# A change to a kernel

A Trainium2 kernel in Tile. Each change is traced through the code before it is run; then its result is given, and at the end why.

## The inputs

The reference program's inputs, by name, type and shape:

~~~text
x: float32 [16, 192, 64, 64]
L0_conv_m0: float32 [192, 3, 1]
L0_conv_m1: float32 [192, 3, 3]
L0_conv_m2: float32 [192, 3, 3]
L0_conv_m3: float32 [192, 1, 3]
L0_conv_b0: float32 [192, 3, 1]
L0_conv_b1: float32 [192, 3, 1]
L0_conv_b2: float32 [192, 3, 1]
L0_conv_b3: float32 [192, 1, 1]
L0_conv_f0: float32 [192, 3, 1]
L0_conv_f1: float32 [192, 3, 1]
L0_conv_f2: float32 [192, 3, 1]
L1_conv_W: float32 [192, 960]
L1_conv_b: float32 [192]
L2_conv_x_proj_weight: float32 [4, 38, 192]
L2_conv_dt_projs_weight: float32 [4, 192, 6]
L2_conv_dt_projs_bias: float32 [4, 192]
L2_conv_A_logs: float32 [768, 16]
L2_conv_Ds: float32 [768]
L3_conv_w3: float32 [192, 1, 3, 3]
L3_conv_w5: float32 [192, 1, 5, 5]
L3_conv_wh: float32 [192, 1, 1, 7]
L3_conv_wv: float32 [192, 1, 7, 1]
L3_conv_pw: float32 [192, 192]
L3_conv_gamma: float32 [192]
L3_conv_beta: float32 [192]
~~~

## The kernel

This version passes the check below. Parts that the changes do not touch are left out, as marked.

~~~python
from contextlib import ExitStack
import numpy as np
import concourse.bass as bass
import concourse.tile as tile
from concourse import mybir
from concourse.bass import ds
from concourse.masks import make_identity
from concourse._compat import with_exitstack
F32 = mybir.dt.float32
BF16 = mybir.dt.bfloat16
AF = mybir.ActivationFunctionType
ALU = mybir.AluOpType
AX = mybir.AxisListType
PSUM = bass.MemoryType.PSUM
DRAM = bass.MemoryType.DRAM
P = 128
C = 192
NT = 3
HW = 64
L = HW * HW
BLOCKS = [(0, 0), (1, 0), (0, 1), (1, 1), (2, 1), (1, 2), (2, 2)]
INTO = [[(n, ji) for n, (ji, jo) in enumerate(BLOCKS) if jo == j] for j in range(NT)]
NG = 6
GR = 96
K, N, R = 4, 16, 6
LC = 1024
NC_ = L // LC
ORDER = (1, 3, 0, 2)
RD = 2 * R
# ... lines 30 to 33 left out
    def __init__(self, tc, engine):
        self._tc, self._engine = tc, engine
# ... lines 36 to 40 left out
class _Engines:
    def __init__(self, tc, in_order):
        nc = tc.nc
        of = (lambda e: _InOrder(tc, e)) if in_order else (lambda e: e)
        self.pe, self.act, self.dve = of(nc.tensor), of(nc.scalar), of(nc.vector)
        self.gps, self.sp = of(nc.gpsimd), of(nc.sync)
        self._in_order, self._table = in_order, None
    def table(self, *names):
        if self._in_order and self._table not in names:
            self._table = names[0]
            self.act.preload_act_table_set(names[0])
TANH = "exp_and_others"
LN = "natural_log_exp_and_others"
SIGMOID = "sigmoid_and_others"
@with_exitstack
def conv_preact_kernel(ctx: ExitStack, tc: tile.TileContext, a: dict):
# ... lines 57 to 59 left out
    npair = x_in.shape[0]
    def row_tiles(ap):
        return ap.rearrange("(j p) l -> p j l", p=P)
    dram = ctx.enter_context(tc.tile_pool(name="dram", bufs=1, space=DRAM))
    x1_d = dram.tile([NT * P, L], F32, name="x1_d")
    x3_d = dram.tile([npair, NT * P, L], F32, name="x3_d")
# ... lines 66 to 73 stand in the diff
    BP = 96
    pick = const.tile([BP, 2 * N], BF16, name="pick")
    pick_mix = const.tile([BP, N, 2, 64], BF16, name="pick_mix")
    for part in range(3):
        rows = slice(32 * part, 32 * part + 32)
        nc.vector.tensor_copy(pick[rows, :], ident[rows, rows])
# ... lines 80 to 84 left out
    def load(name, shape, pool=const):
        t = pool.tile(shape, F32, name="t_" + name, tag="t_" + name)
        nc.sync.dma_start(out=t, in_=a[name])
        return t
    grp = load("grp", [P, len(BLOCKS), P])
    dtw = load("dtw", [RD, K, NT, P])
# ... lines 91 to 94 left out
    wc = const.tile([P, NT, 7, 7], F32, name="wc")
    one_c = const.tile([P, 1], F32, name="one_c")
    minus_c = const.tile([P, 1], F32, name="minus_c")
# ... lines 98 to 107 stand in the diff
    def exp_and_ln():
        tc.keep_in_program_order(nc.scalar.preload_act_table_set("natural_log_exp_and_others"))
    def softplus(o, v, pool, shape, bias=0.0):
        rows = shape[0]
        e = pool.tile([P] + shape[1:], F32, name="sp_e", tag="sp_e")[:rows]
        w1 = pool.tile([P] + shape[1:], F32, name="sp_w", tag="sp_w")[:rows]
        ln = pool.tile([P] + shape[1:], F32, name="sp_l", tag="sp_l")[:rows]
        nc.scalar.activation(e, v, AF.Abs, bias=bias)
        nc.scalar.activation(o, v, AF.Relu, bias=bias)
        nc.scalar.activation(e, e, AF.Exp, scale=-1.0)
        nc.scalar.activation(ln, e, AF.Ln, bias=1.0)
        nc.vector.tensor_scalar(w1, e, 1.0, -1.0, ALU.add, ALU.add)
        nc.gpsimd.tensor_tensor(e, e, w1, ALU.subtract)
        nc.gpsimd.tensor_tensor(ln, ln, e, ALU.add)
        nc.gpsimd.tensor_tensor(o, o, ln, ALU.add)
    exp_and_ln()
    nc.scalar.activation(a_neg, a_neg, AF.Exp)
    nc.vector.tensor_scalar(a_neg, a_neg, -1.0, None, ALU.mult)
    with tc.tile_pool(name="prep", bufs=1) as prep, tc.tile_pool(
        name="prep_ps", bufs=2, space=PSUM
    ) as pps:
        m0 = load("m0", [P, 2 * NG, GR], prep)
        m12 = load("m12", [GR, 2, NG, GR], prep)
# ... lines 131 to 148 stand in the diff
            w12.rearrange("p i g m -> p (i g) m"),
            mask12.unsqueeze(1).to_broadcast([GR, 2 * NG, GR]),
            ALU.mult,
        )
        nc.vector.tensor_tensor(
# ... lines 154 to 181 stand in the diff
        w7x1 = load("w7x1", [P, NT, 7], prep)
        nc.vector.memset(wc, 0.0)
        nc.vector.tensor_copy(wc[:, :, 1:6, 1:6], w5x5)
# ... lines 185 to 188 left out
        ):
            nc.vector.tensor_tensor(part, part, w, ALU.add)
    class Made:
        def __init__(self, n):
            def d(name, shape, dtype=F32):
                return dram.tile(shape, dtype, name=f"{name}{n}")
            self.x2 = d("x2_d", [NT * P, L])
            self.b = d("b_d", [P, L])
            self.c = d("c_d", [P, L])
            self.dt = d("dt_d", [K * RD, L])
            self.bp = d("bp_d", [K, BP, L], BF16)
            self.cp = d("cp_d", [2 * 2 * N, L])
            self.gm = const.tile([P, NT], F32, name=f"gm{n}")
            self.rstd = const.tile([P, NT], F32, name=f"rstd{n}")
    sets = [Made(n) for n in range(2)]
    def image(ap):
        return ap.rearrange("p (h w) -> p h w", w=HW)
    def columns(ap):
        return ap.rearrange("p (h w) -> p w h", w=HW)
    def normalise(eng, o, v, gm, rstd, j):
        eng.tensor_scalar(o, v, gm[:, j : j + 1], rstd[:, j : j + 1], ALU.subtract, ALU.mult)
# ... lines 210 to 215 stand in the diff
        d2 = stat.tile([P, NT], F32, name="d2", tag="d2")
        half = stat.tile([P, NT], F32, name="half", tag="half")
        E.dve.memset(half, -0.5)
        for j in range(NT):
# ... lines 220 to 226 stand in the diff
                        s[:, jo : jo + 1],
                        grp[:, b, :],
                        src[:, ji : ji + 1],
                        start=(n == 0),
                        stop=(n == len(INTO[jo]) - 1),
                    )
                yield
            return s[:, :NT]
        s = yield from mean_of(mean)
        E.dve.tensor_scalar(gm, s, 1.0 / 6.0, None, ALU.mult)
        E.dve.tensor_tensor(d2, mean, gm, ALU.subtract)
        E.dve.tensor_tensor(d2, d2, d2, ALU.mult)
        E.dve.tensor_tensor(d2, d2, mv[:, :, 1], ALU.add)
        s = yield from mean_of(d2)
        E.dve.tensor_scalar(d2, s, 1.0 / 6.0, 1e-5, ALU.mult, ALU.add)
        E.gps.tensor_tensor(rstd, d2, half, ALU.pow)
    def front(i, o, E, ps, deep):
        with tc.tile_pool(name="f_st", bufs=1) as stat:
# ... lines 245 to 249 left out
                def load(u):
                    if u < 4 * NT:
                        j, c = divmod(u, 4)
                        got[u] = pool.tile([P, 1024], F32, name="f0x")
                        E.sp.dma_start(
                            out=got[u], in_=row_tiles(x_in[i])[:, j, 1024 * c : 1024 * c + 1024]
                        )
# ... lines 257 to 266 left out
            yield from group_norm(E, sts[0], stat, ps, gms[0], rstds[0])
            yield
            yield from layer0(i, E, ps, deep, sts[1], gms[0], rstds[0])
            yield from group_norm(E, sts[1], stat, ps, gms[1], rstds[1])
            yield
            yield from layer1(o, E, ps, deep, sts[2], gms[1], rstds[1])
            yield from group_norm(E, sts[2], stat, ps, o.gm, o.rstd)
            yield
            yield from project(o, E, ps)
            yield from split(o, E)
# ... lines 277 to 294 stand in the diff
                        j, c = divmod(ci, 8)
                        xs[ci] = xk.tile([P, 512], F32, name="l0_x", tag=f"l0_x{no}")
# ... lines 297 to 337 stand in the diff
                    E.dve.bn_stats(st[:, j, c, :], x)
                    E.sp.dma_start(out=row_tiles(x1_d)[:, j, 512 * c : 512 * c + 512], in_=x)
                def advance():
# ... lines 341 to 408 stand in the diff
            name="l1r", bufs=6
        ) as rk:
            w1 = w_.tile([P, len(BLOCKS), 5, P], F32, name="w1s")
            E.sp.dma_start(out=w1, in_=a["w1"])
            xps, xrs, after = {}, {}, []
            def rows(c):
                return max(8 * c - 1, 0), min(8 * c + 9, HW)
            def load(c):
                if c < 8:
                    r0, r1 = rows(c)
                    xp = xps[c] = xk.tile([P, NT, 10, 66], F32, name="l1_xp")
                    E.gps.memset(xp[:, :, :, 0:1], 0.0)
                    E.gps.memset(xp[:, :, :, 65:66], 0.0)
                    if c == 0:
                        E.gps.memset(xp[:, :, 0, 1:65], 0.0)
                    if c == 7:
                        E.gps.memset(xp[:, :, 9, 1:65], 0.0)
                    for j in range(NT):
                        E.sp.dma_start(
                            out=xp[:, j, r0 - 8 * c + 1 : r1 - 8 * c + 1, 1:65],
                            in_=image(row_tiles(x1_d)[:, j, HW * r0 : HW * r1]),
                        )
# ... lines 431 to 437 left out
            def norm(c, j):
                if c < 8:
                    r0, r1 = rows(c)
                    v = xps[c][:, j, r0 - 8 * c + 1 : r1 - 8 * c + 1, 1:65]
                    normalise(E.gps, v, v, gm, rstd, j)
            def done(c, jo, p):
# ... lines 444 to 447 left out
                E.sp.dma_start(out=row_tiles(o.x2)[:, jo, 512 * c : 512 * c + 512], in_=x)
            def advance():
                for g in list(after):
                    if next(g, after) is after:
                        after.remove(g)
# ... lines 453 to 455 left out
            for j in range(NT):
                norm(0, j)
                yield
# ... lines 459 to 465 stand in the diff
                            E.pe.matmul(
                                p,
                                w1[:, b, s, :],
# ... lines 469 to 474 left out
                            if at == 4:
                                load(c + 1)
                            if at == 8:
# ... lines 478 to 484 stand in the diff
                yield
                advance()
            yield
    def project(o, E, ps):
        with tc.tile_pool(name="pjw", bufs=1) as w_, tc.tile_pool(name="pjx", bufs=2) as xk:
            less = w_.tile([P, NT], F32, name="less")
            E.dve.tensor_scalar(less, o.gm, -1.0, None, ALU.mult)
            proj = w_.tile([P, NT, 2 * P + K * RD], F32, name="projs")
            E.sp.dma_start(out=proj, in_=a["proj"])
            xns = {}
            def load(c):
                if c < 8:
                    xns[c] = xk.tile([P, NT, 512], F32, name="pj_x")
                    for j in range(NT):
                        E.sp.dma_start(
                            out=xns[c][:, j, :],
                            in_=row_tiles(o.x2)[:, j, 512 * c : 512 * c + 512],
                        )
            load(0)
            yield
            for c in range(8):
                load(c + 1)
# ... lines 507 to 520 stand in the diff
            yield
    def split(o, E):
        with tc.tile_pool(name="sp1", bufs=1) as one, tc.tile_pool(name="sp2", bufs=2) as two:
            nat = one.tile([P, L], F32, name="nat")
            E.sp.dma_start(out=nat[0:64, :], in_=o.b[0:64, :])
            E.sp.dma_start(out=nat[64:128, :], in_=o.c[0:64, :])
            bts = {}
            def load(m):
                if m < NC_:
                    bts[m] = two.tile([P, LC], F32, name="bt")
                    E.sp.dma_start(out=bts[m][64:128, :], in_=o.b[64:128, LC * m : LC * m + LC])
# ... lines 532 to 534 left out
            for m in range(NC_):
                load(m + 1)
                cs = slice(LC * m, LC * m + LC)
# ... lines 538 to 555 left out
    def scans(i, o, st3, nxt):
        E = _Engines(tc, True)
        with ExitStack() as es:
            def pool(name, bufs, **kw):
                return es.enter_context(tc.tile_pool(name=name, bufs=bufs, **kw))
            one = pool("l2one", 1)
            two = pool("l2two", 2)
            hp = pool("l2h", 6)
            cp = pool("l2c", 4)
# ... lines 565 to 571 stand in the diff
                for k in range(K):
                    for m in range(NC_):
# ... lines 574 to 580 stand in the diff
                return v[:, at // HW : (at + n) // HW, :]
            def load_bp(t):
                if t < T:
                    j, k, at, first = todo[t]
                    bps[t] = two.tile([BP, LC], BF16, name="bp")
                    E.sp.dma_start(out=bps[t], in_=o.bp[k, :, at : at + LC])
            def load_dt(t):
                if t < T:
                    j, k, at, first = todo[t]
                    dts[t] = two.tile([RD, LC], F32, name="dt")
                    src = o.dt[RD * k : RD * k + RD, :]
                    if k % 2 == 0:
                        E.sp.dma_start(out=dts[t], in_=src[:, at : at + LC])
                    else:
                        w0 = at // HW
# ... lines 596 to 606 left out
            def load_xc(t):
                if t < T and todo[t][1] == 0:
                    j, k, at, first = todo[t]
                    xcs[t] = two.tile([P, LC], F32, name="xc")
                    E.sp.dma_start(out=xcs[t], in_=row_tiles(o.x2)[:, j, at : at + LC])
            def skip_xc(t):
                if t < T and todo[t][1] == 0:
                    j, k, at, first = todo[t]
# ... lines 615 to 617 left out
            def load_c(s):
                t, n = divmod(s, N)
                j, k, at, first = todo[t]
                cb = cbs[s] = cp.tile([P, LC], F32, name="cb")
                src, row = (o.c, 64 + 16 * k) if k % 2 == 0 else (o.cp, 16 * (k - 1))
                for b, rows in {
                    0: ((0, slice(0, P)),),
                    1: ((0, slice(0, 64)), (1, slice(64, P))),
                    2: ((1, slice(0, P)),),
                }[j]:
                    r = row + N * b + n
                    E.sp.dma_start(
# ... lines 630 to 663 stand in the diff
                E.act.activation(w1, e, AF.Identity, bias=one_c)
                yield
                E.act.activation(w1, w1, AF.Identity, bias=minus_c)
                yield
                E.table(LN)
                E.act.activation(ln, e, AF.Ln, bias=1.0)
                yield
                E.gps.tensor_tensor(e, e, w1, ALU.subtract)
                yield
                E.gps.tensor_tensor(ln, ln, e, ALU.add)
                yield
                E.gps.tensor_tensor(delta, delta, ln, ALU.add)
                yield
# ... lines 677 to 683 stand in the diff
                dA = dAs[s] = two.tile([P, LC], F32, name="dA")
                E.table(TANH, LN)
                E.act.activation(dA, made[t][0], AF.Exp, scale=a_neg[:, k, j, n : n + 1])
            def spread(s):
                t, n = divmod(s, N)
                j, k, at, first = todo[t]
                pbt = pbs[s] = pb.tile([P, LC], F32, name="pbt")
# ... lines 691 to 695 left out
                for c in range(LC // 512):
                    cs = slice(512 * c, 512 * c + 512)
                    E.pe.matmul(pbt[:, cs], w, bps[t][:, cs], start=True, stop=True)
            def scan(s):
                t, n = divmod(s, N)
                j, k, at, first = todo[t]
                if (j, k) not in state:
                    state[j, k] = sp_.tile([P, N], F32, name="state")
# ... lines 704 to 714 left out
            def add_up(s):
# ... lines 716 to 719 left out
                    ysum[t] = py.tile([P, LC], F32, name="ysum")
# ... lines 721 to 728 left out
                for c in range(LC // 512):
                    cs = slice(512 * c, 512 * c + 512)
                    E.pe.matmul(ysum[t][:, cs], ident, h[:, cs], start=False, stop=(n == N - 1))
                if n == N - 1:
                    E.act.copy(seq(X, k, at, LC), image(ysum[t]))
            def finish(j):
                E.sp.dma_start(out=row_tiles(x3_d[i])[:, j, :], in_=X)
                for c in range(8):
                    E.dve.bn_stats(st3[:, j, c, :], X[:, 512 * c : 512 * c + 512])
                    yield
            load_xn(0)
            load_dt(0)
            load_bp(0)
            load_dt(1)
# ... lines 743 to 749 stand in the diff
                load_c(s)
                decay(s)
# ... lines 752 to 757 stand in the diff
                j, k, at, first = todo[t]
                if s + 2 < total:
                    load_c(s + 2)
# ... lines 761 to 763 left out
                if n == 4:
                    load_xc(t + 1)
                scan(s)
# ... lines 767 to 776 stand in the diff
                    load_xn(j + 1)
                if (t + 1) % (K * NC_) == 0 and n == 5:
                    norm_xn(j + 1)
                if n == 12:
# ... lines 781 to 794 stand in the diff
                for _ in g:
                    pass
    def layer3(i, st3):
        E = _Engines(tc, False)
        with tc.tile_pool(name="l3s", bufs=1) as stat, tc.tile_pool(name="l3x", bufs=1) as xk, tc.tile_pool(
            name="l3w", bufs=1
        ) as w_, tc.tile_pool(name="l3", bufs=2) as wk, tc.tile_pool(
            name="l3_pt", bufs=2, space=PSUM
        ) as pt, tc.tile_pool(name="l3_pz", bufs=4, space=PSUM) as pz:
            S = HW + 6
            xp = xk.tile([P, NT, S, S], F32, name="xp")
            inside = slice(3, 3 + HW)
            for j in range(NT):
                nc.sync.dma_start(
                    out=xp[:, j, inside, inside], in_=image(row_tiles(x3_d[i])[:, j, :])
                )
            pw = load("pw", [P, len(BLOCKS), P], w_)
            diag = w_.tile([P, NT, PE_TAPS, P], F32, name="diag")
            for edge in (slice(0, 3), slice(3 + HW, S)):
# ... lines 814 to 816 left out
            for j in range(NT):
                for t, (ty, tx) in enumerate(TAPS[:PE_TAPS]):
                    nc.gpsimd.tensor_scalar(
                        diag[:, j, t, :], ident, wc[:, j, ty, tx : tx + 1], None, ALU.mult
# ... lines 821 to 827 stand in the diff
                normalise(nc.vector, v, v, gm, rstd, j)
            zst = stat.tile([P, NT, 8, 6], F32, name="zst")
            for c in range(4):
                ys = []
                for j in range(NT):
                    ps = pt.tile([P, 1024], F32, name="l3_p")
                    for h in range(2):
                        for t, (ty, tx) in enumerate(TAPS[:PE_TAPS]):
                            r0 = 16 * c + 8 * h + ty
                            nc.tensor.matmul(
                                ps[:, 512 * h : 512 * h + 512],
# ... lines 839 to 844 left out
                    before = ps
# ... lines 846 to 857 left out
                for jo in range(NT):
                    z = wk.tile([P, 1024], F32, name="z")
                    for h in range(2):
                        ps = pz.tile([P, 512], F32, name="zp", tag="ps")
# ... lines 862 to 869 left out
                        nc.scalar.copy(z[:, 512 * h : 512 * h + 512], ps)
# ... lines 871 to 874 left out
            zmv = stat.tile([P, NT, 2], F32, name="zmv")
            for j in range(NT):
                nc.vector.bn_aggr(zmv[:, j, :], zst[:, j, :, :].rearrange("p c s -> p (c s)"))
            nc.sync.dma_start(out=zstat_d[i], in_=zmv.rearrange("p j s -> p (j s)"))
    def pair(i, q, more):
        with tc.tile_pool(name="st3", bufs=1) as p3:
# ... lines 881 to 888 stand in the diff
        with tc.For_i(0, looped, 2) as i:
            pair(i, 0, i + 1)
# ... lines 891 to 893 left out
    with tc.tile_pool(name="fin", bufs=1) as fin, tc.tile_pool(
        name="fin_ps", bufs=1, space=PSUM
    ) as fps:
        same = load("same", [P, NT, NT, P], fin)
# ... lines 898 to 906 left out
        scale = fin.tile([P, NT], F32, name="scale")
# ... lines 908 to 923 left out
        ps = over_images(zs[:, :, :, 0])
# ... lines 925 to 930 left out
        ps = over_images(dev)
# ... lines 932 to 936 left out
        with tc.tile_pool(name="last", bufs=2) as lp:
# ... lines 938 to 958 left out
def _groups(v):
    return np.ascontiguousarray(v.reshape(NG, 32, 3).transpose(2, 1, 0).reshape(GR, NG))
def _layout(v):
# ... lines 962 to 965 left out
    m0 = v["L0_conv_m0"].reshape(NG, 32, 3)
# ... lines 967 to 972 left out
    o["m12"] = np.zeros((GR, 2, NG, GR), f)
    o["mask12"] = np.zeros((GR, GR), f)
    for n, name in enumerate(("L0_conv_m1", "L0_conv_m2")):
# ... lines 976 to 981 left out
    o["m3"] = np.zeros((GR, NG, 32), f)
    m = v["L0_conv_m3"].reshape(NG, 32, 3)
# ... lines 984 to 990 stand in the diff
    w = v["L1_conv_W"].reshape(C, 5, C).transpose(2, 0, 1)
    o["w1"] = np.ascontiguousarray(_blocks(w).transpose(0, 1, 3, 2))
# ... lines 993 to 996 left out
    for b in range(2):
        of = slice(b * C, (b + 1) * C)
# ... lines 999 to 1020 left out
    same = (row[:, None] == row[None, :]).astype(f).reshape(NT, P, NT, P)
# ... lines 1022 to 1028 left out
    shape = arrays["in_x"].shape
# ... lines 1030 to 1040 left out
~~~

## The check

Each version is built for the chip and then run in the instruction-level simulator with its race detector on. The run must end, and the outputs must be finite and agree with the reference within bounds. A version can fail by a data race, a semaphore race, a deadlock, NaN or inf, wrong values, a read of memory that it has not written, or a refusal by the build. The simulator fills memory that was never written with NaN and refuses most reads of bytes that still belong to an earlier tile. Tile gives a tile its slot at its first write; tiles of one tag take their slots in the order in which the code first writes them, while other ready work may be reordered; a deadlock over slots is found when the kernel is built.

## Change 1, to the kernel above

~~~diff
--- before.py
+++ after.py
@@ -66,8 +66,8 @@
     z_d = dram.tile([npair, NT * P, L], F32, name="z_d")
     zstat_d = dram.tile([npair, P, NT * 2], F32, name="zstat_d")
     w0_d = dram.tile([P, 2 * NG, GR], F32, name="w0_d")
-    w12_d = dram.tile([GR, 2, NG, GR], F32, name="w12_d")
-    w3_d = dram.tile([GR, NG, 32], F32, name="w3_d")
+    wm_d = dram.tile([P, NG, 2 * GR + 32], F32, name="wm_d")
+    wt_d = dram.tile([GR, NG, GR + 64], F32, name="wt_d")
     const = ctx.enter_context(tc.tile_pool(name="const", bufs=1))
     ident = const.tile([P, P], F32, name="ident")
     make_identity(nc, ident)
@@ -98,10 +98,11 @@
     nc.vector.memset(one_c, 1.0)
     nc.vector.memset(minus_c, -1.0)
     tf = const.tile([GR, 3, NG], F32, name="tf")
-    bias0 = const.tile([GR, NG, 2], F32, name="bias0")
-    bias1 = const.tile([GR, NG, 2], F32, name="bias1")
-    bias2 = const.tile([GR, NG, 2], F32, name="bias2")
-    bias3 = const.tile([P, NT, 2], F32, name="bias3")
+    bias = const.tile([GR, 3, NG], F32, name="bias")
+    bias3 = const.tile([P, NT], F32, name="bias3")
+    side = const.tile([P, 2], F32, name="side")
+    nc.vector.memset(side[:, 0:1], -0.5)
+    nc.vector.memset(side[:, 1:2], 0.5)
     nc.vector.tensor_tensor(dsk[:, 0, :], dsk[:, 0, :], dsk[:, 1, :], ALU.add)
     nc.vector.tensor_tensor(dsk[:, 2, :], dsk[:, 2, :], dsk[:, 3, :], ALU.add)
     nc.vector.tensor_tensor(dsk[:, 0, :], dsk[:, 0, :], dsk[:, 2, :], ALU.add)
@@ -131,18 +132,15 @@
         m3 = load("m3", [GR, NG, 32], prep)
         mask0 = load("mask0", [P, 2 * NG, GR], prep)
         mask12 = load("mask12", [GR, GR], prep)
-        m0r = load("m0r", [GR, NG], prep)
         b012 = load("b012", [GR, 3, NG], prep)
         b3c = load("b3c", [P, NT], prep)
         f012 = load("f012", [GR, 3, NG], prep)
         w0 = prep.tile([P, 2 * NG, GR], F32, name="w0")
         w12 = prep.tile([GR, 2, NG, GR], F32, name="w12")
         w3 = prep.tile([GR, NG, 32], F32, name="w3")
-        sp0 = prep.tile([GR, NG], F32, name="sp0")
         softplus(w0, m0, prep, [P, 2 * NG, GR])
         softplus(w12, m12, prep, [GR, 2, NG, GR])
         softplus(w3, m3, prep, [GR, NG, 32])
-        softplus(sp0, m0r, prep, [GR, NG])
         nc.vector.tensor_tensor(w0, w0, mask0, ALU.mult)
         nc.vector.tensor_tensor(
             w12.rearrange("p i g m -> p (i g) m"),
@@ -154,28 +152,54 @@
             w3, w3, mask12[:, 0:32].unsqueeze(1).to_broadcast([GR, NG, 32]), ALU.mult
         )
         nc.scalar.activation(tf, f012, AF.Tanh)
-        for s, off in ((0, -0.5), (1, 0.5)):
-            nc.vector.scalar_tensor_tensor(
-                bias0[:, :, s], sp0, off, b012[:, 0, :], ALU.mult, ALU.add
-            )
-        for i, (src, dst) in enumerate(((bias0, bias1), (bias1, bias2))):
+        nc.vector.tensor_copy(bias[:, 0, :], b012[:, 0, :])
+        for i in range(2):
             for g in range(NG):
-                pb = pps.tile([GR, 2], F32, name="pb", tag="pb")
-                nc.tensor.matmul(pb, w12[:, i, g, :], src[:, g, :], start=True, stop=True)
+                pb = pps.tile([GR, 1], F32, name="pb", tag="pb")
+                nc.tensor.matmul(pb, w12[:, i, g, :], bias[:, i, g : g + 1], start=True, stop=True)
                 nc.vector.tensor_scalar(
-                    dst[:, g, :], pb, b012[:, i + 1, g : g + 1], None, ALU.add
+                    bias[:, i + 1, g : g + 1], pb, b012[:, i + 1, g : g + 1], None, ALU.add
                 )
         for j in range(NT):
-            pb3 = pps.tile([P, 2], F32, name="pb3", tag="pb3")
+            pb3 = pps.tile([P, 1], F32, name="pb3", tag="pb3")
             for q in range(4):
                 g = (4 * j + q) % NG
                 nc.tensor.matmul(
-                    pb3[32 * q : 32 * q + 32, :], w3[:, g, :], bias2[:, g, :], start=True, stop=True
+                    pb3[32 * q : 32 * q + 32, :],
+                    w3[:, g, :],
+                    bias[:, 2, g : g + 1],
+                    start=True,
+                    stop=True,
                 )
-            nc.vector.tensor_scalar(bias3[:, j, :], pb3, b3c[:, j : j + 1], None, ALU.add)
+            nc.vector.tensor_scalar(bias3[:, j : j + 1], pb3, b3c[:, j : j + 1], None, ALU.add)
+        wm = prep.tile([P, NG, 2 * GR + 32], F32, name="wm")
+        wt = prep.tile([GR, NG, GR + 64], F32, name="wt")
+        def product(name, m, n, left_t, right):
+            o = prep.tile([P, P], F32, name=name, tag=name, bufs=2)[:m, :n]
+            p = pps.tile([P, P], F32, name="prod", tag="prod")[:m, :n]
+            nc.tensor.matmul(p, left_t, right, start=True, stop=True)
+            nc.vector.tensor_copy(o, p)
+            return o
+        for g in range(NG):
+            r = 32 * (g % 4)
+            w1, w2 = w12[:, 0, g, :], w12[:, 1, g, :]
+            w1_t = product("w1_t", GR, GR, w1, ident[:GR, :GR])
+            w2_t = product("w2_t", GR, GR, w2, ident[:GR, :GR])
+            into = prep.tile([GR, P], F32, name="into", tag="into", bufs=2)
+            nc.vector.tensor_scalar(into[:, :GR], ident[:GR, :GR], tf[:, 0, g : g + 1], None, ALU.mult)
+            nc.vector.tensor_copy(
+                into[:, GR:], product("w0_t", GR, 32, w0[:, g, :], ident[:, r : r + 32])
+            )
+            w23 = product("w23", GR, 32, w2_t, w3[:, g, :])
+            w12_ = product("w1w2", GR, GR, w1_t, w2)
+            w123 = product("w123", GR, 32, w1_t, w23)
+            for o, n, m in ((0, GR, w1), (GR, GR, w12_), (2 * GR, 32, w123)):
+                nc.vector.tensor_copy(wm[:, g, o : o + n], product("m", P, n, into, m))
+            for o, n, m, b in ((0, GR, w2, 1), (GR, 32, w23, 1), (GR + 32, 32, w3[:, g, :], 2)):
+                nc.vector.tensor_scalar(wt[:, g, o : o + n], m, tf[:, b, g : g + 1], None, ALU.mult)
         nc.sync.dma_start(out=w0_d, in_=w0)
-        nc.sync.dma_start(out=w12_d, in_=w12)
-        nc.sync.dma_start(out=w3_d, in_=w3)
+        nc.sync.dma_start(out=wm_d, in_=wm)
+        nc.sync.dma_start(out=wt_d, in_=wt)
         w3x3 = load("w3x3", [P, NT, 3, 3], prep)
         w5x5 = load("w5x5", [P, NT, 5, 5], prep)
         w1x7 = load("w1x7", [P, NT, 7], prep)
@@ -210,6 +234,19 @@
     def on_scalar(E, o, v, less, rstd, j):
         E.act.activation(o, v, AF.Identity, bias=less[:, j : j + 1])
         E.act.activation(o, o, AF.Copy, scale=rstd[:, j : j + 1])
+    class Banks:
+        def __init__(self, pool, many):
+            self._pool, self._kept, self._many = pool, 0, many
+        def _tile(self, name, which):
+            return self._pool.tile([P, 512], F32, name=name, tag=f"ps{which}")
+        def __call__(self, name, which=None):
+            if which is None:
+                which = self._kept = (self._kept + 1) % self._many
+            elif which % 2:
+                self._kept = which
+            return self._tile(name, which)
+        def spare(self, name):
+            return self._tile(name, 1 - self._kept)
     def group_norm(E, st, stat, ps, gm, rstd):
         mv = stat.tile([P, NT, 2], F32, name="mv", tag="mv")
         mean = stat.tile([P, NT], F32, name="mean", tag="mean")
@@ -220,7 +257,7 @@
             E.dve.bn_aggr(mv[:, j, :], st[:, j, :, :].rearrange("p c s -> p (c s)"))
         E.dve.tensor_copy(mean, mv[:, :, 0])
         def mean_of(src):
-            s = ps.tile([P, 512], F32, name="gn_sum", tag="ps")
+            s = ps("gn_sum")
             for jo in range(NT):
                 for n, (b, ji) in enumerate(INTO[jo]):
                     E.pe.matmul(
@@ -277,18 +314,17 @@
     def layer0(i, E, ps, deep, st, gm, rstd):
         with tc.tile_pool(name="l0w", bufs=1) as w_, tc.tile_pool(name="l0x", bufs=4) as xk, tc.tile_pool(
             name="l0", bufs=2
-        ) as wk:
+        ) as wk, tc.tile_pool(name="l0m", bufs=3) as mk:
             less = w_.tile([P, NT], F32, name="less")
             E.dve.tensor_scalar(less, gm, -1.0, None, ALU.mult)
             w0 = w_.tile([P, 2 * NG, GR], F32, name="w0s")
-            w12 = w_.tile([GR, 2, NG, GR], F32, name="w12s")
-            w3 = w_.tile([GR, NG, 32], F32, name="w3s")
+            wm = w_.tile([P, NG, 2 * GR + 32], F32, name="wms")
+            wt = w_.tile([GR, NG, GR + 64], F32, name="wts")
             E.sp.dma_start(out=w0, in_=w0_d)
-            E.sp.dma_start(out=w12, in_=w12_d)
-            E.sp.dma_start(out=w3, in_=w3_d)
-            biases = (bias0, bias1, bias2)
+            E.sp.dma_start(out=wm, in_=wm_d)
+            E.sp.dma_start(out=wt, in_=wt_d)
             def stream(chunks, no):
-                xs, xns, lus, tails = {}, {}, {}, []
+                xs, xms, m0s, lus, tails = {}, {}, {}, {}, []
                 def load(at):
                     if at < len(chunks):
                         ci = chunks[at]
@@ -297,41 +333,58 @@
                         E.sp.dma_start(
                             out=xs[ci], in_=row_tiles(x_in[i])[:, j, 512 * c : 512 * c + 512]
                         )
-                def norm(at):
+                def norm(at, step):
                     if at < len(chunks):
                         ci = chunks[at]
-                        xns[ci] = wk.tile([P, 512], F32, name="l0_xn", tag=f"l0_xn{no}")
-                        on_scalar(E, xns[ci], xs[ci], less, rstd, ci // 8)
-                def act(p, t, b, g):
-                    for s in range(2):
-                        t[s] = wk.tile([GR, 512], F32, name="t", tag=f"t{s}{no}")
-                        E.table(TANH, SIGMOID)
-                        E.act.activation(t[s], p[s], AF.Tanh, bias=biases[b][:, g, s : s + 1])
-                def combine(p, t, b, g):
-                    out = []
-                    for s in range(2):
-                        l = wk.tile([GR, 512], F32, name="l", tag=f"l{s}{no}")
-                        E.dve.scalar_tensor_tensor(
-                            l, t[s], tf[:, b, g : g + 1], p[s], ALU.mult, ALU.add
+                        j = ci // 8
+                        if step == 0:
+                            xms[ci] = wk.tile([P, 2, 512], F32, name="l0_xm", tag=f"l0_xm{no}")
+                            E.act.activation(
+                                xms[ci][:, 0, :], xs[ci], AF.Identity, bias=less[:, j : j + 1]
+                            )
+                        else:
+                            for s in (1, 0):
+                                E.act.activation(
+                                    xms[ci][:, s, :],
+                                    xms[ci][:, 0, :],
+                                    AF.Identity,
+                                    scale=rstd[:, j : j + 1],
+                                    bias=side[:, s : s + 1],
+                                )
+                units = [(ci, h, q) for ci in chunks for h in range(2) for q in range(4)]
+                def x_rows(u):
+                    if u < len(units):
+                        ci, h, q = units[u]
+                        m0s[u] = mk.tile([P, 2, 256], F32, name="m0", tag=f"m0{no}")
+                        E.sp.dma_start(
+                            out=m0s[u][GR:, :, :],
+                            in_=xms[ci][32 * q : 32 * q + 32, :, 256 * h : 256 * h + 256],
                         )
-                        out.append(l)
-                    return out
+                def sides(t):
+                    return t.rearrange("p (s l) -> p s l", s=2)
+                def tanh(t, p, b, g):
+                    E.table(TANH, SIGMOID)
+                    E.act.activation(t, p, AF.Tanh, bias=bias[:, b, g : g + 1])
                 def tail(ci):
                     j, c = divmod(ci, 8)
                     lu, x = lus.pop(ci), xs.pop(ci)
                     sg = wk.tile([P, 512], F32, name="sg", tag=f"sg{no}")
                     E.gps.tensor_tensor(sg, lu[:, 0, :], lu[:, 1, :], ALU.add)
                     yield
+                    yield
                     E.act.activation(sg, sg, AF.Sign)
                     yield
                     E.gps.tensor_tensor(lu, lu, sg.unsqueeze(1).to_broadcast([P, 2, 512]), ALU.mult)
+                    yield
                     yield
                     E.table(SIGMOID)
                     E.act.activation(lu, lu, AF.Sigmoid, scale=-1.0)
                     yield
                     E.gps.tensor_tensor(sg, lu[:, 1, :], lu[:, 0, :], ALU.subtract)
                     yield
+                    yield
                     E.act.activation(sg, sg, AF.Abs)
+                    yield
                     yield
                     E.dve.scalar_tensor_tensor(x, sg, 1e-6, x, ALU.max, ALU.add)
                     yield
@@ -341,68 +394,94 @@
                     for g in list(tails):
                         if next(g, tails) is tails:
                             tails.remove(g)
-                units = [(*divmod(ci, 8), q) for ci in chunks for q in range(4)]
-                def first(u):
-                    j, c, q = units[u]
-                    p0 = ps.tile([GR, 512], F32, name="p0", tag="ps")
-                    E.pe.matmul(p0, w0[:, 4 * j + q, :], xns[8 * j + c], start=True, stop=True)
-                    t = [None, None]
-                    act([p0, p0], t, 0, (4 * j + q) % NG)
-                    return [p0, p0], t
+                def close(before):
+                    if before is None:
+                        return
+                    (ci, h, q), p3, t2 = before
+                    j = ci // 8
+                    g = (4 * j + q) % NG
+                    rows = slice(32 * q, 32 * q + 32)
+                    E.pe.matmul(p3[rows, :], wt[:, g, GR + 32 :], t2, start=False, stop=True)
+                    if q == 3:
+                        if h == 0:
+                            lus[ci] = wk.tile([P, 2, 512], F32, name="lu", tag=f"lu{no}")
+                        E.act.activation(
+                            lus[ci][:, :, 256 * h : 256 * h + 256],
+                            sides(p3),
+                            AF.Identity,
+                            bias=bias3[:, j : j + 1],
+                        )
+                        if h == 1:
+                            tails.append(tail(ci))
                 load(0)
                 load(1)
-                yield
-                norm(0)
-                yield
-                p, t = first(0)
-                for u, (j, c, q) in enumerate(units):
-                    ci, g = 8 * j + c, (4 * j + q) % NG
-                    for b in range(2):
-                        yield
-                        advance()
-                        if b == 1 and q == 2:
-                            load(u // 4 + 2)
-                        if b == 1 and q == 3:
-                            norm(u // 4 + 1)
-                        l = combine(p, t, b, g)
-                        p = []
-                        for s in range(2):
-                            p1 = ps.tile([GR, 512], F32, name="p1", tag="ps")
-                            E.pe.matmul(p1, w12[:, b, g, :], l[s], start=True, stop=True)
-                            p.append(p1)
-                        t = [None, None]
-                        act(p, t, b + 1, g)
-                    yield
+                yield "l0"
+                norm(0, 0)
+                yield "l0"
+                norm(0, 1)
+                yield "l0"
+                x_rows(0)
+                x_rows(1)
+                yield "l0"
+                before, p3 = None, None
+                for u, (ci, h, q) in enumerate(units):
+                    j, at = ci // 8, u // 8
+                    g = (4 * j + q) % NG
+                    rows = slice(32 * q, 32 * q + 32)
                     advance()
-                    l = combine(p, t, 2, g)
+                    m0 = m0s.pop(u)
+                    p = ps("p", 2 * no)[:GR]
+                    E.pe.matmul(
+                        p,
+                        w0[:, 4 * j + q, :],
+                        xms[ci][:, :, 256 * h : 256 * h + 256],
+                        start=True,
+                        stop=True,
+                    )
+                    tanh(m0[:GR], sides(p), 0, g)
+                    close(before)
+                    x_rows(u + 2)
+                    yield "l0"
+                    advance()
+                    p = ps("p", 2 * no)[:GR]
+                    E.pe.matmul(p, wm[:, g, :GR], m0, start=True, stop=True)
+                    t1 = wk.tile([GR, 512], F32, name="t1", tag=f"t1{no}")
+                    tanh(t1, p, 1, g)
                     if q == 0:
-                        lus[ci] = wk.tile([P, 2, 512], F32, name="lu", tag=f"lu{no}")
-                    rows = slice(32 * q, 32 * q + 32)
-                    p3s = []
-                    for s in range(2):
-                        p3 = ps.tile([P, 512], F32, name="p3", tag="ps")
-                        E.pe.matmul(p3[rows, :], w3[:, g, :], l[s], start=True, stop=True)
-                        E.act.activation(
-                            lus[ci][rows, s, :], p3[rows, :], AF.Identity, bias=bias3[rows, j, s : s + 1]
-                        )
-                    if u + 1 < len(units):
-                        p, t = first(u + 1)
-                    if q == 3:
-                        xns.pop(ci)
-                        tails.append(tail(ci))
+                        p3 = ps("p3", 2 * no + 1)
+                    E.pe.matmul(p3[rows, :], wm[:, g, 2 * GR :], m0, start=True, stop=False)
+                    if h == 0 and q == 2:
+                        load(at + 2)
+                    if h == 1 and q < 2:
+                        norm(at + 1, q)
+                    yield "l0"
+                    advance()
+                    p = ps("p", 2 * no)[:GR]
+                    E.pe.matmul(p, wm[:, g, GR : 2 * GR], m0, start=True, stop=False)
+                    E.pe.matmul(p, wt[:, g, :GR], t1, start=False, stop=True)
+                    t2 = wk.tile([GR, 512], F32, name="t2", tag=f"t2{no}")
+                    tanh(t2, p, 2, g)
+                    E.pe.matmul(p3[rows, :], wt[:, g, GR : GR + 32], t1, start=False, stop=False)
+                    before = (ci, h, q), p3, t2
+                    if h == 1 and q == 3:
+                        xms.pop(ci)
+                    yield "l0"
+                close(before)
                 while tails:
-                    yield
+                    yield "l0"
                     advance()
                 yield
             streams = [stream(list(range(n, 8 * NT, 3)), n) for n in range(3)] if deep else [
                 stream(list(range(8 * NT)), 0)
             ]
             while streams:
+                kind = None
                 for g in list(streams):
-                    if next(g, streams) is streams:
+                    kind = next(g, streams)
+                    if kind is streams:
                         streams.remove(g)
                 if streams:
-                    yield
+                    yield kind
             yield
     def layer1(o, E, ps, deep, st, gm, rstd):
         with tc.tile_pool(name="l1w", bufs=1) as w_, tc.tile_pool(name="l1x", bufs=2) as xk, tc.tile_pool(
@@ -459,7 +538,7 @@
             for c in range(8):
                 at = 0
                 for jo in range(NT):
-                    p = ps.tile([P, 512], F32, name="l1_p", tag="ps")
+                    p = ps("l1_p")
                     n, last = 0, 5 * len(INTO[jo]) - 1
                     for b, ji in INTO[jo]:
                         for s, (dy, dx) in enumerate(((0, 0), (0, 1), (0, -1), (1, 0), (-1, 0))):
@@ -478,7 +557,7 @@
                                 load_r(c + 1)
                             if at in (15, 20, 25):
                                 norm(c + 1, at // 5 - 3)
-                            yield
+                            yield 1 / 3
                             advance()
                     after.append(done(c, jo, p))
             while after:
@@ -507,14 +586,14 @@
                 xn = xns.pop(c)
                 for j in range(NT):
                     on_scalar(E, xn[:, j, :], xn[:, j, :], less, o.rstd, j)
-                    yield
+                    yield 0.4
                 for to, d0, m in ((o.b, 0, P), (o.c, P, P), (o.dt, 2 * P, K * RD)):
-                    p = ps.tile([P, 512], F32, name="pj_p", tag="ps")[:m]
+                    p = ps("pj_p")[:m]
                     for j in range(NT):
                         E.pe.matmul(
                             p, proj[:, j, d0 : d0 + m], xn[:, j, :], start=(j == 0), stop=(j == NT - 1)
                         )
-                        yield
+                        yield 0.4
                     r = xk.tile([P, 512], F32, name="pj_r", tag="pj_r")[:m]
                     E.act.copy(r, p)
                     E.sp.dma_start(out=to[:, 512 * c : 512 * c + 512], in_=r)
@@ -565,7 +644,7 @@
             sp_ = pool("l2s", 3)
             pb = pool("l2_pb", 2, space=PSUM)
             py = pool("l2_py", 1, space=PSUM)
-            ps = pool("l2_ps", 2, space=PSUM)
+            ps = Banks(pool("l2_ps", 1, space=PSUM), 2)
             X = one.tile([P, L], F32, name="X")
             todo = []
             for j in range(NT):
@@ -574,7 +653,7 @@
                         todo.append((j, k, (m if k < 2 else NC_ - 1 - m) * LC, m == 0))
             T = len(todo)
             total = T * N
-            xns, xcs, state, bps, dts, made, ysum, pds = {}, {}, {}, {}, {}, {}, {}, {}
+            xns, xcs, state, bps, dts, made, ysum = {}, {}, {}, {}, {}, {}, {}
             cbs, dAs, pbs, hs = {}, {}, {}, {}
             def seq(t, k, at, n):
                 v = image(t) if k % 2 == 0 else columns(t)
@@ -630,34 +709,28 @@
                         out=cb[rows, :],
                         in_=src[r : r + 1, at : at + LC].to_broadcast([rows.stop - rows.start, LC]),
                     )
-            def step_v(t):
-                j, k, at, first = todo[t]
-                ps_ = pds[t] = pb.tile([P, LC], F32, name="pbt")
-                v = dts.pop(t)
-                if k % 2:
-                    v = v.rearrange("p (h w) -> p w h", w=LC // HW)
-                else:
-                    v = image(v)
-                n = v.shape[1] // 2
-                for h in range(2):
-                    E.pe.matmul(
-                        ps_[:, 512 * h : 512 * h + 512],
-                        dtw[:, k, j, :],
-                        v[:, n * h : n * h + n, :],
-                        start=True,
-                        stop=True,
-                    )
             def step_rest(t):
                 j, k, at, first = todo[t]
                 bias = dtb[:, k, j : j + 1]
-                v = pds.pop(t)
+                dt = dts.pop(t)
+                if k % 2:
+                    dt = dt.rearrange("p (h w) -> p w h", w=LC // HW)
+                else:
+                    dt = image(dt)
                 delta = two.tile([P, LC], F32, name="delta")
                 e = one.tile([P, LC], F32, name="sp_e")
                 w1 = one.tile([P, LC], F32, name="sp_w")
                 ln = one.tile([P, LC], F32, name="sp_l")
-                E.act.activation(e, v, AF.Abs, bias=bias)
-                E.act.activation(delta, v, AF.Relu, bias=bias)
-                yield
+                n = dt.shape[1] // 2
+                for h in range(2):
+                    v = ps.spare("v")
+                    cs = slice(512 * h, 512 * h + 512)
+                    E.pe.matmul(
+                        v, dtw[:, k, j, :], dt[:, n * h : n * h + n, :], start=True, stop=True
+                    )
+                    E.act.activation(e[:, cs], v, AF.Abs, bias=bias)
+                    E.act.activation(delta[:, cs], v, AF.Relu, bias=bias)
+                    yield
                 E.table(TANH, LN)
                 E.act.activation(e, e, AF.Exp, scale=-1.0)
                 yield
@@ -677,7 +750,7 @@
                 du = two.tile([P, LC], F32, name="du")
                 E.gps.tensor_tensor(image(du), image(delta), seq(xns[j], k, at, LC), ALU.mult)
                 made[t] = delta, du
-            when_step = (0, 1, 3, 4, 5, 7, 9, 11, 13)
+            when_step = (0, 1, 2, 3, 4, 5, 7, 9, 11, 13)
             def decay(s):
                 t, n = divmod(s, N)
                 j, k, at, first = todo[t]
@@ -743,7 +816,6 @@
             load_xc(0)
             norm_xn(0)
             skip_xc(0)
-            step_v(0)
             for _ in step_rest(0):
                 pass
             for s in range(2):
@@ -752,6 +824,7 @@
                 spread(s)
             fr = front(*nxt, E, ps, False) if nxt is not None else iter(())
             fin = iter(())
+            kind = None
             gstep = None
             for s in range(total):
                 t, n = divmod(s, N)
@@ -767,10 +840,7 @@
                 if s + 2 < total:
                     decay(s + 2)
                 if n == 0:
-                    gstep = iter(())
-                    if t + 1 < T:
-                        step_v(t + 1)
-                        gstep = step_rest(t + 1)
+                    gstep = step_rest(t + 1) if t + 1 < T else iter(())
                 if s + 2 < total:
                     spread(s + 2)
                 if (t + 2) % (K * NC_) == 0 and n == 14:
@@ -781,14 +851,21 @@
                     skip_xc(t + 1)
                 if n > 3:
                     next(fin, None)
-                if n > 0:
-                    next(fr, None)
+                if kind != "l0":
+                    done = 0
+                    while done < 0.99 and kind != "l0":
+                        kind = next(fr, 1)
+                        done += kind if isinstance(kind, float) else 1
+                elif n not in (0, 5):
+                    kind = next(fr, None)
                 if n in when_step:
                     next(gstep, None)
                 if s >= LATE:
                     add_up(s - LATE)
                     if (s - LATE + 1) % (K * NC_ * N) == 0:
                         fin = finish(j - 1)
+                if kind == "l0" and n in (7, 9, 11, 13, 15):
+                    kind = next(fr, None)
             for s in range(total - LATE, total):
                 add_up(s)
             for g in (finish(NT - 1), fr):
@@ -821,7 +898,8 @@
                     )
             gm = stat.tile([P, NT], F32, name="gm")
             rstd = stat.tile([P, NT], F32, name="rstd")
-            for _ in group_norm(E, st3, stat, pz, gm, rstd):
+            banks = lambda name: pz.tile([P, 512], F32, name=name, tag="ps")
+            for _ in group_norm(E, st3, stat, banks, gm, rstd):
                 pass
             for j in range(NT):
                 v = xp[:, j, inside, inside]
@@ -881,8 +959,8 @@
             st3 = p3.tile([P, NT, 8, 6], F32, name="st3")
             scans(i, sets[q], st3, None if more is None else (more, sets[1 - q]))
             layer3(i, st3)
-    with tc.tile_pool(name="f_ps", bufs=8, space=PSUM) as ps:
-        for _ in front(0, sets[0], _Engines(tc, False), ps, True):
+    with tc.tile_pool(name="f_ps", bufs=1, space=PSUM) as ps:
+        for _ in front(0, sets[0], _Engines(tc, False), Banks(ps, 8), True):
             pass
     looped = max(npair - 2, 0) // 2 * 2
     if looped:
@@ -984,7 +1062,6 @@
     for i in range(3):
         for g in range(NG):
             o["m3"][32 * i + c32, g, c32] = m[g, :, i]
-    o["m0r"] = _groups(v["L0_conv_m0"][:, :, 0])
     o["b012"] = np.stack([_groups(v[f"L0_conv_b{n}"][:, :, 0]) for n in range(3)], axis=1)
     o["f012"] = np.stack([_groups(v[f"L0_conv_f{n}"][:, :, 0]) for n in range(3)], axis=1)
     o["b3c"] = _rows(v["L0_conv_b3"][:, 0, 0])
~~~

### Trace

1. Hunks in order.
 - DRAM `w12_d`, `w3_d` become `wm_d` [128,6,224] and `wt_d` [96,6,160].
 - Const `bias0..2` become `bias` [96,3,6]; `bias3` becomes [128,3]; `side` holds -0.5/0.5.
 - Prep drops `m0r`/`sp0`, uses one-column bias matmuls, adds `product`, `into`, `wm`, `wt` and PSUM tag `prod`.
 - `Banks` gives tags `ps0..`, one buffer each; `group_norm` calls it.
 - `layer0` has new weights, `xms`, `m0s` (pool `l0m`, 3), `t1`, `t2`, `p` on tag 2*no and `p3` on 2*no+1.
 - `layer1` and `project` yield floats and call `ps(...)`.
 - `scans` has `Banks(...,2)`, no `step_v`, `v` from `spare`, ten `when_step` entries and new pacing.
 - `layer3` uses a lambda; the first front uses `Banks(ps, 8)`; the host drops `m0r`.

2. PSUM space. Prep has tags `pb`, `pb3`, `prod`, two slots each: 6 banks. Scans: `l2_pb` is 2 × 4096 B = 4 banks, `l2_py` 2, `ps0` and `ps1` 2: 8 in all. The deep front touches at most `ps0..ps7`. All fit.

3. Does `product` transpose correctly? `lhsT.T @ rhs` with `left_t`=w1 and identity gives w1^T. Then `product("w23", GR, 32, w2_t, w3)` is w2·w3, `w12_` is w1·w2, `w123` is w1·w2·w3. `into` is [diag(f0) | W0^T], columns 0..95 and 96..127. For g=5, r=32 and `w0[:, 5, :]` is unit 4·1+1, whose rows start at 32. `product("m", P, n, into, m)` gives rows 0..95 f0·m and rows 96..127 W0·m. With m0 = [tanh ; x], `wm[:, g, :GR]` yields W1^T(W0^T x + f0 t0), the old p1. Units 6..11 reuse g modulo 6 with the same compact 32 columns.

4. Second and third stages. p2 = (W1W2)^T part plus `wt[:, g, :GR]`=f1·w2 on t1. p3 = w123 part + f1·w23 on t1 + f2·w3 on t2. The slices 0:96, 96:128, 128:160 match the loop's offsets 0, GR, GR+32. The old offset `sp0*off` entered through bias0; now x itself carries ±0.5 into masked softplus w0, so the same term appears in p and propagates. `bias[:, 0]` is b012. Values agree.

5. `norm`. Step 0 writes plane 0 with x-mean; step 1 writes plane 1 from plane 0, then plane 0 in place, with scale rstd and bias from `side`. Side 0 is -0.5 as before. Order (1, 0) keeps the source intact.

6. Who writes m0 rows 96..127? `x_rows` by DMA from xms rows 32q..32q+31, halves of 256: [32,2,256] both sides. Rows 0..95 come from tanh. All 128 rows are written before `wm` reads. First trips: x_rows(0), x_rows(1) follow norm(0,1). At u=4, part 2, norm(1,0); u=5, part 2, norm(1,1); u=6, part 1, x_rows(8) reads xms of chunk 1: present. Last chunk: `u < len(units)` and `at < len(chunks)` guard. m0 live set at u is u, u+1, u+2 against 3 slots; consumers of u-1 are already emitted.

7. `p3` accumulation. Each q opens quadrant q with `start=True`, M=32. The Trainium skill's PSUM page says `first_mm` clears the bank only on the quadrants written, so quadrants 0..2 keep partial sums. q=2's close happens in part 1 of q=3; q=3's close in part 1 of the next q=0, before the new `ps("p3")` in part 2. The last is closed after the loop. `p` opens with True and adds t1 with False. In one bank the order of writes is PE's own. Evacuation reads all four quadrants after q=3's stop.

8. Other slots. xs has 4: at h=0, q=2 of chunk at, chunk at+2 takes the slot of at-2, whose tail of roughly a dozen advances ended inside the 24 advances of chunk at-1. lu has 2; xms 2: chunk at+1 takes that of at-1, popped and fully emitted. Closed.

9. `step_rest` nexts: v0, v1, Exp, w1, w1, Ln, e, ln, delta, finish: ten, against ten `when_step` entries, the last at n=13. `decay(s+2)` needs `made[t+1]` at n=14. Met. `dts.pop` at n=0 still precedes reuse, since t+2's slot is that of t.

10. `spare` in layer0: `p3` sets kept=1, so v takes `ps0`. Every p in `ps0` has its tanh emitted before the yield. Before the first p3, kept may be 0, and `ps1` is then idle. In `project` the copy of the previous p is emitted before the next p toggles kept. `gn_sum` is read before the next call.

11. `spare` in layer1: can v take a bank whose last tile is unread? Tile A ends in bank 0, `after.append(done(...))`, B takes bank 1, one matmul, `yield 1/3`. A pause here leaves A's reader untraced, and `spare` is bank 0. Since 35 matmuls per c is not a multiple of 3, such a pause at n=0 or 1 is conceivable. v's matmul then waits for A's reader, traced at the next `advance`. If that reader is on VectorE, what precedes it is `scan(s+1)`, whose `spread` and `decay` were emitted at s-1, ahead of v; VectorE goes on and v follows. If it is on ScalarE, v's Abs, kept ahead in order, would wait on v, which waits on that reader: a cycle. The body of `done` is left out, as is LATE, which decides when h slots return.

12. Pacing. The inner loop adds at least 1/3 per trip and an exhausted front gives 1, so it ends: three thirds reach 0.99. "l0" skips n=0 and 5 but adds five steps at 7..15: 19 per 16 trips. Leftovers are drained at the end.

13. Build items. The 3-D moving operands against a 2-D output match the shape form of the `dtw` matmul. K=96 with output rows 32q was used by w3. No GpSimd op meets PSUM. SBUF in layer0 grows by about 6 KiB in scans; the total cannot be formed from the printed lines. `bufs=2` per tile has no printed precedent.

14. Weighing. Algebra, quadrant accumulation, m0 rows and step counts close. The riskiest new access is v in the spare bank during layer1. On the printed lines no cycle is established, because A's reader comes at the next advance and need not queue behind v. SBUF growth is the next doubt. The forecast is a pass, with a deadlock as the likeliest alternative.

Verdict before the run: it passes the check (chance of passing: 69 in 100).

### Result

The version passed the check.

## Why change 1 passed

A near version deadlocked:

~~~text
DeadlockException: Deadlock detected!
Tile v_5788 (needed by I-5789, InstMatmult from kernel.py::39) is waiting for a slot of tag 'ps0' of pool 'l2_ps' (bufs=1); all of that tag's slots are held by gn_sum_5781.
Tile cb_5837 (needed by I-5838, InstDMACopy from kernel.py::39) is waiting for a slot of tag 'cb' (without tag= or offset=, a tile's tag is its name) of pool 'l2c' (bufs=4); all of that tag's slots are held by cb_5749, cb_5765, cb_5794, cb_5815.
If the tiles on a line above must be live at the same time, raise bufs= for their tag or give some of them another tag.
  line 1106, in kernel: with tile.TileContext(nc) as tc:
~~~

From that version to this one:

~~~diff
--- before.py
+++ after.py
@@ -237,9 +237,15 @@
     class Banks:
         def __init__(self, pool, many):
-            self._pool, self._turn, self._many = pool, 0, many
+            self._pool, self._kept, self._many = pool, 0, many
+        def _tile(self, name, which):
+            return self._pool.tile([P, 512], F32, name=name, tag=f"ps{which}")
         def __call__(self, name, which=None):
             if which is None:
-                which = self._turn = (self._turn + 1) % self._many
-            return self._pool.tile([P, 512], F32, name=name, tag=f"ps{which}")
+                which = self._kept = (self._kept + 1) % self._many
+            elif which % 2:
+                self._kept = which
+            return self._tile(name, which)
+        def spare(self, name):
+            return self._tile(name, 1 - self._kept)
     def group_norm(E, st, stat, ps, gm, rstd):
         mv = stat.tile([P, NT, 2], F32, name="mv", tag="mv")
@@ -378,6 +384,8 @@
                     yield
                     yield
-                    yield
-                    E.dve.scalar_tensor_tensor(x, sg, 1e-6, x, ALU.abs_max, ALU.add)
+                    E.act.activation(sg, sg, AF.Abs)
+                    yield
+                    yield
+                    E.dve.scalar_tensor_tensor(x, sg, 1e-6, x, ALU.max, ALU.add)
                     yield
                     E.dve.bn_stats(st[:, j, c, :], x)
@@ -716,5 +724,5 @@
                 n = dt.shape[1] // 2
                 for h in range(2):
-                    v = ps("v", 0)
+                    v = ps.spare("v")
                     cs = slice(512 * h, 512 * h + 512)
                     E.pe.matmul(
~~~

The easiest place to break is a step matmul for `v` issued while a front accumulation is half built. In `mean_of`, `s = ps("gn_sum")` takes a bank, then `yield` pauses after each `jo`; the read of `s` comes only after all three. `scans` uses `_Engines(tc, True)`, so PE work keeps program order.

The near version took `v = ps("v", 0)`, always tag `ps0`. When `gn_sum` sat there, `v` waited for its only slot, while `gn_sum`'s remaining matmuls, which must precede its read, likely stood behind `v` on PE. The message names `v_5788` waiting on `ps0`, held by `gn_sum_5781`. The `cb` line is likely a consequence, as the scan's stalled PE work keeps all four slots.

Here `__call__` records the turn in `_kept`, and `spare` uses `1 - self._kept`, so `v` never takes the bank under accumulation. `elif which % 2` extends this to layer0's long-lived `p3` in `ps1`; its `p` in `ps0` has its `tanh` issued before any yield. The original kernel put `v` in pool `pb`, away from `gn_sum`'s tag. The rule comes from the code's in-order mode, the one-buffer tags and the message. The `abs_max` edit has no part in the named wait.

On a chip. No chip run of this version is shown, and a pass in the simulator leaves that open.

The trace in hindsight. The forecast was right. Step 10 decided it with the `spare` banks, but for `gn_sum` it says only that it is "read before the next call". It leaves out the yields inside `mean_of` between matmuls, where the near version stuck; `spare` covers them.

The counts hold: ten nexts, 19 front steps per 16, about 6 KiB growth (5888 B).

Step 11 rested on the left-out body of `done` and on LATE. A pause there is real in form: layer1 groups end at yields 10, 25 and 35, so a three-yield turn aligned from the start ends at 36, just after a new first matmul. The pass settles that no such wait closed a cycle in this build. It also settles step 13's doubts over space and per-tile `bufs=2`.

To carry over. When interleaved, in-order generators share single-slot PSUM tags, list each tile still unread at every yield, partial accumulations included, and check that the other stream's request cannot name that tag while the tile's remaining matmuls or its reader would stand behind that request.
